# Column-index constant kept in PSUM for the one-hot compares, with the message accumulators moved to that bank and the pick banks cut from five to four

A Trainium2 kernel in raw Bass, reviewed for correctness before it was run.

## The reference

~~~python
import numpy as np
import jax
import jax.numpy as jnp
def _softmax(x, axis=-1):
    return jax.nn.softmax(x, axis=axis)
def _gelu(x):
    return jax.nn.gelu(x, approximate=True)
def _silu(x):
    return jax.nn.silu(x)
def _sigmoid(x):
    return jax.nn.sigmoid(x)
def _layernorm(x, axis=-1, eps=1e-05):
    m = jnp.mean(x, axis=axis, keepdims=True)
    v = jnp.var(x, axis=axis, keepdims=True)
    return (x - m) / jnp.sqrt(v + eps)
def _scatter_add(tgt, idx, src, axis=0):
    return tgt.at[idx].add(src)
def _segment_sum(src, seg, n):
    return jax.ops.segment_sum(src, seg, n)
kernel_name = 'mk_gnn_preln_d1_gnn_r8_5a7bb6'
def setup_inputs(seed: int=0):
    np.random.seed(seed)
    _w = jnp.asarray
    def _rec_inputs():
        import jax
        import jax.numpy as jnp
        _gk = jax.random.key(seed)
        x = 0.0001712 + 1 * jax.random.normal(jax.random.fold_in(_gk, 1), (12500, 16), jnp.float32)
        src = jax.random.randint(jax.random.fold_in(_gk, 2), (400000,), 0, 12500, jnp.int32)
        dst = jax.random.randint(jax.random.fold_in(_gk, 3), (400000,), 0, 12500, jnp.int32)
        _o = jnp.argsort(dst, stable=True)
        src = src[_o]
        dst = dst[_o]
        edge_attr_8 = 0.000714719 + 1.00021 * jax.random.normal(jax.random.fold_in(_gk, 11), (400000, 8), jnp.float32)
        return (x, src, dst, edge_attr_8)
    x, src, dst, edge_attr_8 = _rec_inputs()
    def _L0_gnn_setup():
        import jax, jax.numpy as jnp
        import numpy as np
        N_NODES = 6250
        N_EDGES = 50000
        D = 16
        E_FEAT = 8
        N_LAYERS = 3
        BN_EPS = 1e-05
        def _nnconv(x, src, dst, edge_attr, ew, eb, rw, rb):
            W = (edge_attr @ ew + eb).reshape(edge_attr.shape[0], x.shape[1], rw.shape[1])
            xj = x[src]
            msg = jnp.einsum('ei,eio->eo', xj, W)
            agg = jax.ops.segment_sum(msg, dst, num_segments=x.shape[0])
            return agg + x @ rw + rb
        def _batchnorm(x, gamma, beta):
            mean = jnp.mean(x, axis=0)
            var = jnp.mean(jnp.square(x - mean), axis=0)
            return (x - mean) * jax.lax.rsqrt(var + BN_EPS) * gamma + beta
        key = jax.random.key(seed)
        ks = jax.random.split(key, 12)
        x = jax.random.normal(ks[0], (N_NODES, D), dtype=jnp.float32)
        edge_index = jax.random.randint(ks[1], (2, N_EDGES), 0, N_NODES, dtype=jnp.int64)
        edge_attr = jax.random.normal(ks[2], (N_EDGES, E_FEAT), dtype=jnp.float32)
        s = 0.1
        edge_w = jax.random.normal(ks[3], (N_LAYERS, E_FEAT, D * D), dtype=jnp.float32) * s
        edge_b = jax.random.normal(ks[4], (N_LAYERS, D * D), dtype=jnp.float32) * s
        root_w = jax.random.normal(ks[5], (N_LAYERS, D, D), dtype=jnp.float32) * s
        root_b = jax.random.normal(ks[6], (N_LAYERS, D), dtype=jnp.float32) * s
        bn_gamma = jnp.ones((N_LAYERS - 1, D), dtype=jnp.float32)
        bn_beta = jnp.zeros((N_LAYERS - 1, D), dtype=jnp.float32)
        pred_w = jax.random.normal(ks[7], (D, D), dtype=jnp.float32) * s
        pred_b = jax.random.normal(ks[8], (D,), dtype=jnp.float32) * s
        return {'x': x, 'edge_index': edge_index, 'edge_attr': edge_attr, 'edge_w': edge_w, 'edge_b': edge_b, 'root_w': root_w, 'root_b': root_b, 'bn_gamma': bn_gamma, 'bn_beta': bn_beta, 'pred_w': pred_w, 'pred_b': pred_b}
    _L0_gnn_all = _L0_gnn_setup()
    _L0_gnn_in = {k: v for k, v in _L0_gnn_all.items() if k in ('edge_w', 'edge_b', 'root_w', 'root_b', 'bn_gamma', 'bn_beta', 'pred_w', 'pred_b')}
    del _L0_gnn_all
    return {'x': x, 'src': src, 'dst': dst, 'edge_attr_8': edge_attr_8, 'L0_gnn_edge_w': _L0_gnn_in['edge_w'], 'L0_gnn_edge_b': _L0_gnn_in['edge_b'], 'L0_gnn_root_w': _L0_gnn_in['root_w'], 'L0_gnn_root_b': _L0_gnn_in['root_b'], 'L0_gnn_bn_gamma': _L0_gnn_in['bn_gamma'], 'L0_gnn_bn_beta': _L0_gnn_in['bn_beta'], 'L0_gnn_pred_w': _L0_gnn_in['pred_w'], 'L0_gnn_pred_b': _L0_gnn_in['pred_b']}
def reference(x, src, dst, edge_attr_8, L0_gnn_edge_w, L0_gnn_edge_b, L0_gnn_root_w, L0_gnn_root_b, L0_gnn_bn_gamma, L0_gnn_bn_beta, L0_gnn_pred_w, L0_gnn_pred_b):
    import jax
    import jax.numpy as jnp
    def _L0_gnn_ref(x, edge_index, edge_attr, edge_w, edge_b, root_w, root_b, bn_gamma, bn_beta, pred_w, pred_b):
        import jax, jax.numpy as jnp
        import numpy as np
        N_NODES = 6250
        N_EDGES = 50000
        D = 16
        E_FEAT = 8
        N_LAYERS = 3
        BN_EPS = 1e-05
        def _nnconv(x, src, dst, edge_attr, ew, eb, rw, rb):
            W = (edge_attr @ ew + eb).reshape(edge_attr.shape[0], x.shape[1], rw.shape[1])
            xj = x[src]
            msg = jnp.einsum('ei,eio->eo', xj, W)
            agg = jax.ops.segment_sum(msg, dst, num_segments=x.shape[0])
            return agg + x @ rw + rb
        def _batchnorm(x, gamma, beta):
            mean = jnp.mean(x, axis=0)
            var = jnp.mean(jnp.square(x - mean), axis=0)
            return (x - mean) * jax.lax.rsqrt(var + BN_EPS) * gamma + beta
        src, dst = (edge_index[0], edge_index[1])
        h = x
        for i in range(N_LAYERS - 1):
            h = _nnconv(h, src, dst, edge_attr, edge_w[i], edge_b[i], root_w[i], root_b[i])
            h = _batchnorm(h, bn_gamma[i], bn_beta[i])
            h = jax.nn.relu(h)
        h = _nnconv(h, src, dst, edge_attr, edge_w[-1], edge_b[-1], root_w[-1], root_b[-1])
        h = jax.nn.relu(h)
        return h @ pred_w + pred_b
    edge_index = jnp.stack([src, dst])
    h = jnp.maximum(_layernorm(x, axis=-1), 0.0)
    x = x + _L0_gnn_ref(h, edge_index, edge_attr_8, L0_gnn_edge_w, L0_gnn_edge_b, L0_gnn_root_w, L0_gnn_root_b, L0_gnn_bn_gamma, L0_gnn_bn_beta, L0_gnn_pred_w, L0_gnn_pred_b)
    return x
_drawn_inputs = setup_inputs
def setup_inputs(seed=0):
    import zlib
    import numpy as np
    out = dict(_drawn_inputs(seed))
    spreads = {'L0_gnn_bn_gamma': (1.0, 0.2), 'L0_gnn_bn_beta': (0.0, 0.1)}
    factors = {'L0_gnn_root_b': 7.314}
    for name, (base, spread) in spreads.items():
        noise = np.random.default_rng([zlib.crc32(name.encode()), seed]).standard_normal(out[name].shape)
        drawn = base * np.exp(spread * noise) if base else spread * noise
        out[name] = jnp.asarray(drawn.astype(out[name].dtype))
    for name, factor in factors.items():
        out[name] = (out[name] * factor).astype(out[name].dtype)
    return out
~~~

## The kernel before

This version passed the check below.

Parts that the change does not touch are left out, as marked.

~~~python
from contextlib import ExitStack
import concourse.bass as bass
from concourse import mybir
P = 128
ALU = mybir.AluOpType
ACT = mybir.ActivationFunctionType
AX_X = mybir.AxisListType.X
F32 = mybir.dt.float32
F32R = mybir.dt.float32r
I16 = mybir.dt.int16
I32 = mybir.dt.int32
U8 = mybir.dt.uint8
TILES = 25
RUN = 5
BLOCKS = TILES // RUN
PICKED = 10
FETCHED = TILES - PICKED
FOLD = 4
FOLD_BITS = 2
BANKS = 5
SLOTS = 5
PAIR = 2
GANG = 4
SPAN = 100
SHIFTS = 4
QUAD = 4
PARTS = (slice(0, 5), slice(5, 10))
HALF = 5
KEYS = 3
TURNS = 3
BREATH = 7
TRIPLE = 3
WIN = 32
FAR_WIN = 112
NODE_P = 125
ROOM = 4
SUB = 4
EPS = 1e-5
CREDIT = SLOTS
def gnn_kernel(nc, x, src, dst, edge_attr, edge_w, edge_b, root_w, root_b, gamma, beta, pred_w, pred_b, out):
    N, D = x.shape
    E, F = edge_attr.shape
    L = edge_w.shape[0]
    FD = F * D
    GE = P * TILES
    G = E // GE
    BODIES = G // SLOTS
    PER = N // NODE_P
    CHUNKS = PER // SUB
    CN = NODE_P * SUB
    NB = G * BLOCKS
    R = -(-NB // GANG)
    QROUNDS = QUAD * BLOCKS // GANG
    FAR = -(-N // FAR_WIN)
    assert E == G * GE and G == BODIES * SLOTS and FD == P and D * (F + 1) <= 512
    assert GANG * WIN == P and QROUNDS * SPAN <= 512 and FETCHED % RUN == PICKED % RUN == 0 and NB == BLOCKS * G
    assert N == NODE_P * PER and PER == CHUNKS * SUB and CHUNKS % SLOTS == 0 and CN <= 512
    FINE = -(-N // (P * FOLD))
    SELW = FINE * D
    assert SELW <= 512
    table = nc.dram_tensor("node_table", [N, D], F32, kind="Internal").ap()
    keys = nc.dram_tensor("edge_keys", [G * PICKED, P], I16, kind="Internal").ap()
# ... lines 63 to 65 left out
    with ExitStack() as ctx:
        def sb(name, shape, dt=F32):
            return ctx.enter_context(nc.sbuf_tensor(name, shape, dt))
        def ps(name, shape):
            return ctx.enter_context(nc.psum_tensor(name, shape, F32))
        def sem(name):
            return ctx.enter_context(nc.semaphore(name))
        idx = [sb(f"idx{u}", [P, FETCHED], I32) for u in range(SLOTS)]
        ea = [sb(f"ea{u}", [P, TILES, F]) for u in range(SLOTS)]
        WIDTH = D + FD
        TAKEN = slice(FETCHED, TILES)
# ... lines 77 to 95 left out
        NODES = FOLD * SELW
# ... lines 97 to 104 left out
        GP = G * PICKED
        USED = max(PER * D, NODES)
# ... lines 107 to 139 left out
        low_id_i = sb("low_id_i", [P, FOLD], I32)
        col = sb("col", [P, P])
        row = sb("row", [P, 1])
        ident = sb("ident", [P, P])
        eps = sb("eps", [P, 1])
        z = [sb(f"z{i}", [P, D + FD]) for i in range(PAIR)]
        zT = sb("zT", [P, QROUNDS, SPAN])
        zxT = sb("zxT", [D, QROUNDS, SPAN])
        low_c = sb("low_c", [G, BLOCKS])
        ones = sb("ones", [P, P])
# ... lines 150 to 161 left out
        bn_diag = sb("bn_diag", [D, 2 * D])
        far_idx, far_ea, far_rel = (
            distance[i][:].rearrange("p a b -> p (a b)").bitcast(dt)[:, 0:n]
            for i, dt, n in ((0, I32, RUN), (1, F32, RUN * F), (2, F32, RUN)))
        far_ea = far_ea.rearrange("p (j f) -> p j f", f=F)
        far_hot = spread[:].rearrange("p a b c -> p (a b c)")[:, 0:RUN * FAR_WIN].rearrange("p (j w) -> p j w", w=FAR_WIN)
        far_z = z[0][0:FAR_WIN, :]
        far_zT = sb("far_zT", [P, FAR_WIN])
        far_zxT = sb("far_zxT", [D, FAR_WIN])
        far_col = sb("far_col", [P, 1])
        far_col_i = sb("far_col_i", [P, 1], I32)
        bank = [ps(f"bank{i}", [P, 512]) for i in range(8)]
        QUADS = -(-G // QUAD)
        p_z = [bank[i][:, 0:D + FD] for i in range(PAIR)]
        p_zT, p_zxT = bank[2][:, 0:SPAN], bank[2][0:D, SPAN:2 * SPAN]
        p_agg = [bank[2][q % GANG * WIN:q % GANG * WIN + D, q // GANG * SPAN:(q // GANG + 1) * SPAN]
                 for q in range(QROUNDS)]
        p_far, p_far_agg = bank[0][0:FAR_WIN, 0:D + FD], bank[1][0:D, 0:FAR_WIN]
        p_farT, p_farxT = bank[2][:, 0:FAR_WIN], bank[2][0:D, FAR_WIN:2 * FAR_WIN]
        p_sel = [bank[3 + i][:, 0:SELW] for i in range(BANKS)]
        p_t = [bank[i][0:NODE_P, 0:SUB * D].rearrange("p (m d) -> p m d", d=D) for i in range(TURNS)]
        WIDE = TILES * F
        p_norm = bank[6][0:NODE_P, 0:2 * D]
        p_r = [bank[i][0:D, 0:CN].rearrange("d (m p) -> d m p", m=SUB) for i in range(TURNS, 2 * TURNS)]
        p_root = [bank[TURNS + i // GANG][i % GANG * WIN:i % GANG * WIN + D, 0:CN].rearrange("d (m p) -> d m p", m=SUB)
                  for i in range(2 * GANG)]
        s_const = sem("const_loaded")
        s_dst = sem("dst_loaded")
        s_iota = sem("iota_done")
        s_v = sem("vector_step")
        s_base = sem("base_step")
        s_baseT = sem("base_step_of_tensor")
        s_flag = sem("flag_ready")
        s_ident = sem("ident_ready")
        s_var = sem("variance_ready")
        s_std = sem("std_ready")
        s_rows = sem("rows_ready")
        s_table = sem("table_written")
# ... lines 200 to 215 left out
        s_keyT = sem("keys_transposed")
        s_key16 = sem("keys_in_int16")
        s_keyd = sem("keys_written")
        s_key = [sem(f"keys_loaded{u}") for u in range(SLOTS)]
        s_nload = sem("nodes_loaded")
        s_tail = sem("tail_cleared")
        s_split = sem("upper_parts_ready")
        s_nodes = sem("nodes_split")
        s_dist = sem("distances_ready")
        s_low = sem("low_onehot_ready")
        s_pick = sem("tile_picked")
        s_taken = sem("pick_taken")
        s_mask = sem("masks_ready")
        s_xg = sem("picks_summed")
        s_xc = sem("rows_copied")
        s_hot = sem("onehot_ready")
        s_prod = sem("products_ready")
        s_seg = sem("segments_summed")
        s_merge = sem("merge_onehot_ready")
        s_z = sem("round_copied")
        s_T = sem("sums_transposed")
        s_zT = sem("transposed_copied")
        s_mm = sem("messages_ready")
        s_add = sem("messages_added")
        s_x = sem("x_loaded")
        s_out = sem("output_written")
        s_mark = sem("wait_passed")
        s_fgo = sem("far_group_begun")
        s_fload = sem("far_edges_loaded")
        s_fgath = sem("far_gathered")
        s_fprod = sem("far_products_ready")
# ... lines 247 to 265 left out
        def rounds_done(g):
            return R if g == G - 1 else BLOCKS * (g + 1) // GANG
        def rounds_of(g):
            return range(rounds_done(g - 1) if g else 0, rounds_done(g))
        def quad_rounds(q):
            return range(q * QROUNDS, min((q + 1) * QROUNDS, R))
        def landed(eng, layer, g):
            eng.wait_ge(s_gath[g % SLOTS], (layer * BODIES + g // SLOTS + 1) * 16 * FETCHED)
# ... lines 274 to 281 left out
        def _(sp):
# ... lines 283 to 289 left out
            sp.dma_start(pw[:], pred_w).then_inc(s_const, 16)
            sp.dma_start(pb[:], pred_b[None, :].to_broadcast([NODE_P, D])).then_inc(s_const, 16)
            def write_table(layer):
                sp.wait_ge(s_rows, layer + 1)
# ... lines 294 to 316 left out
            def load_keys(layer, b, u):
                sp.wait_ge(s_keyd, 16)
                sp.wait_ge(s_low, (layer * G + b * SLOTS) * 2 + (2 * u + 2 * CREDIT - 2))
                sp.dma_start(
                    key[u % KEYS][:].rearrange("p t e -> p (t e)"),
                    keys[bass.ds((b * SLOTS + u) * PICKED, PICKED), :].rearrange("(a t) e -> a (t e)", a=1)
                    .to_broadcast([P, PICKED * P])).then_inc(s_key[u], 16)
            AHEAD = 2
            def load_others(layer):
# ... lines 326 to 356 left out
        def _(pool):
# ... lines 358 to 370 left out
            def gather(layer):
                pool.wait_ge(s_table, layer * 16 + 16)
                apart(pool)
                for b in range(BODIES):
                    for u in range(SLOTS):
# ... lines 376 to 378 left out
                        for j in range(FETCHED):
                            if j == BREATH and b * SLOTS + u:
                                landed(pool, layer, b * SLOTS + u - 1)
                            pool.indirect_dma_start(
                                out=xg[u][:, j, :], out_offset=None, in_=table[:, :],
                                in_offset=bass.IndirectOffsetOnAxis(ap=idx[u][:, j:j + 1], axis=0),
                            ).then_inc(s_gath[u], 16)
                far = farthest(pool)
                with pool.If(far > WIN - 1):
                    gather_far(layer)
                pool.sem_inc(s_mark, 1)
# ... lines 390 to 392 left out
        def _(dve):
# ... lines 394 to 398 left out
            dve.sem_inc(s_dist, 1)
            for _ in range(2 * CREDIT):
                dve.sem_inc(s_low, 1)
            for _ in range(PICKED):
                dve.sem_inc(s_taken, 1)
            def clear_tail():
                nc.vector.memset(nodes_raw[:, :, N // (P * FOLD):FINE, :], 0.0).then_inc(s_tail, 1)
            for _ in range(CREDIT):
                dve.sem_inc(s_prod, 1)
                dve.sem_inc(s_add, 1)
                dve.sem_inc(s_node, 1)
            dve.wait_ge(s_iota, 2 + FOLD)
            nc.vector.tensor_scalar(low_id[:], low_id_i[:], -1.0, None, ALU.mult)
            nc.vector.memset(one[:], 1.0)
            nc.vector.tensor_copy(col[:], col_i[:])
            nc.vector.memset(eps[:], EPS)
            nc.vector.memset(agg[:, N:N + FAR_WIN], 0.0)
            nc.vector.memset(base_f[:, NB:R * GANG], float(-(1 << 14)))
            step(nc.vector.tensor_copy(row[:], row_i[:]))
            nc.vector.tensor_scalar(ident[:], col[:], row[:, 0:1], None, ALU.is_equal).then_inc(s_ident, 1)
            dve.wait_ge(s_x, 16)
            step(nc.vector.tensor_reduce(ln_m[:], x_nm, AX_X, ALU.add))
            step(nc.vector.tensor_scalar(ln_m[:], ln_m[:], 1.0 / D, None, ALU.mult))
            ln_mb = ln_m[:].unsqueeze(2).to_broadcast([NODE_P, PER, D])
            step(nc.vector.tensor_tensor(rows, x_nm, ln_mb, ALU.subtract))
            squares = (spread[0:NODE_P, :, :, :].rearrange("p a b c -> p (a b c)")[:, 0:PER * D]
                       .rearrange("p (m d) -> p m d", d=D))
            step(nc.vector.tensor_tensor(squares, rows, rows, ALU.mult))
            nc.vector.tensor_reduce(ln_v[:], squares, AX_X, ALU.add).then_inc(s_var, 1)
            dve.wait_ge(s_std, 1)
            step(nc.vector.reciprocal(ln_r[:], ln_v[:]))
            ln_rb = ln_r[:].unsqueeze(2).to_broadcast([NODE_P, PER, D])
            step(nc.vector.tensor_tensor(rows, rows, ln_rb, ALU.mult))
            clear_tail()
            nc.vector.tensor_scalar(rows, rows, 0.0, None, ALU.max).then_inc(s_rows, 1)
            dve.wait_ge(s_src, 32)
            step(nc.vector.tensor_scalar(src_int, src_pick, 7 + FOLD_BITS, None, ALU.logical_shift_right))
            step(nc.vector.tensor_copy(fine[:].rearrange("p (g j) -> p g j", g=G), src_int))
            step(nc.vector.tensor_scalar(src_int, src_pick, P * FOLD - 1, None, ALU.bitwise_and))
            nc.vector.tensor_copy(key_f, src_int).then_inc(s_keyf, 1)
            for c in range(PICKED):
                dve.wait_ge(s_keyT, c + 1)
                nc.vector.tensor_copy(key16[:, c, :], bank[c % 2][0:G, 0:P]).then_inc(s_key16, 1)
            dve.wait_ge(s_dst, 32)
            step(nc.vector.tensor_copy(dst_at, dst_at.bitcast(I32)))
# ... lines 444 to 446 left out
            dve.wait_ge(s_baseT, 1)
            nc.vector.tensor_reduce(low_c[:, 0:GANG], bank[0][0:G, 0:GANG * P].rearrange("g (c p) -> g c p", p=P), AX_X,
                                    ALU.min)
            step(nc.vector.tensor_reduce(low_c[:, GANG:BLOCKS], bank[2][0:G, 0:P], AX_X, ALU.min))
            for c in range(BLOCKS):
                last = nc.vector.tensor_scalar(low_d[:, c * G:(c + 1) * G], ident[0:G, 0:G], low_c[:, c:c + 1], None,
                                               ALU.mult)
            last.then_inc(s_base, 1)
            dve.wait_ge(s_baseT, 2)
            nc.vector.tensor_copy(base_f[:, 0:GANG * G], bank[1][:, 0:GANG * G])
            step(nc.vector.tensor_copy(base_f[:, GANG * G:NB], bank[2][:, P:P + G]))
            base_4 = base_f[:].rearrange("p (r c) -> p r c", c=GANG)
            apart_4 = apart_f.rearrange("p (r c) -> p r c", c=GANG)
# ... lines 460 to 481 left out
            def root_sums(layer):
                for c, u, n in node_chunks(dve, layer * 2 * CHUNKS):
                    dve.wait_ge(s_root, n + (1 + CREDIT))
                    nc.vector.tensor_scalar(run_of(c), p_root[c % len(p_root)], rb_all[:, bass.ds(layer, 1)], None,
                                            ALU.add).then_inc(s_node, 1)
                dve.wait_ge(s_node, (layer * 2 + 1) * CHUNKS + CREDIT)
                apart(dve)
            def segments_far(layer):
                with dve.Fori(0, NB) as n:
# ... lines 491 to 493 left out
                    nc.vector.tensor_scalar(far_rel, dst_rel[:, bass.ds(n, 1), :].rearrange("p n j -> p (n j)"),
                                            float(FAR_WIN - WIN), None, ALU.add).then_inc(s_fv, 1)
                    nc.vector.tensor_scalar(far_col[:], base_f[:, bass.ds(n, 1)], float(WIN - FAR_WIN), None,
                                            ALU.add).then_inc(s_fv, 1)
                    dve.wait_ge(s_fload, m0 * 32 + 32)
                    dve.wait_ge(s_fgath, m0 * (16 * RUN) + 16 * RUN)
                    products(x_far, x_far[:, :, 0:D], far_ea).then_inc(s_fprod, 1)
                    with dve.Fori(0, FAR) as w:
                        m = m0 * FAR + w
                        dve.wait_ge(s_fv, done + w * 3 + 2)
                        nc.vector.tensor_scalar(far_rel, far_rel, -float(FAR_WIN), None, ALU.add).then_inc(s_fv, 1)
                        nc.vector.tensor_scalar(far_col[:], far_col[:], float(FAR_WIN), float(N), ALU.add,
                                                ALU.min).then_inc(s_fv, 1)
                        dve.wait_ge(s_fv, done + w * 3 + 4)
                        onehots(far_hot, far_rel).then_inc(s_fhot, 1)
                        nc.vector.tensor_copy(far_col_i[:], far_col[:]).then_inc(s_fv, 1)
                        dve.wait_ge(s_fv, done + w * 3 + 5)
                        apart(dve)
                        base = dve.value_load(far_col_i[0:1, 0:1], min_val=0, max_val=N)
                        here = agg[:, bass.ds(base, FAR_WIN)]
                        dve.wait_ge(s_fmm, m + 1)
                        nc.vector.tensor_tensor(here, here, p_far_agg, ALU.add).then_inc(s_fadd, 1)
                        dve.wait_ge(s_fadd, m + 1)
                        apart(dve)
            def onehots(buf, rel):
                _, tiles, wide = buf.shape
                return nc.vector.tensor_tensor(
                    buf, col[:, 0:wide].unsqueeze(1).to_broadcast([P, tiles, wide]),
                    rel.unsqueeze(2).to_broadcast([P, tiles, wide]), ALU.is_equal)
            def products(buf, rows_of, features):
                tiles = buf.shape[1]
                xj = rows_of.unsqueeze(2).to_broadcast([P, tiles, F, D])
                ef = features.unsqueeze(3).to_broadcast([P, tiles, F, D])
                return nc.vector.tensor_tensor(
                    buf[:, :, D:D + FD].rearrange("p j (f d) -> p j f d", d=D), xj, ef, ALU.mult)
            def split_nodes(layer):
                dve.wait_ge(s_keyd, 16)
                dve.wait_ge(s_nload, (layer + 1) * (16 * (FOLD + 1)))
                nc.vector.tensor_scalar(nodes_cut.bitcast(I32), nodes_raw.bitcast(I32), -(1 << 12), None,
                                        ALU.bitwise_and).then_inc(s_split, 1)
                dve.wait_ge(s_split, layer + 1)
                upper, lower = (nodes[i][:].rearrange("p k d f -> p k f d") for i in (1, 0))
                nc.vector.tensor_copy(upper, nodes_cut)
                nc.vector.tensor_tensor(lower, nodes_raw, nodes_cut, ALU.subtract).then_inc(s_nodes, 1)
                dve.wait_ge(s_nodes, layer + 1)
            def compare_targets(layer, b, u):
                k = layer * G + b * SLOTS + u
                dve.wait_ge(s_seg, k + CREDIT - 1)
                n = (b * SLOTS + u) * BLOCKS
                onehots(hot[k % PAIR][:], dst_rel[:, n:n + BLOCKS, :].rearrange("p n j -> p (n j)")).then_inc(s_hot, 1)
            def set_masks(layer, b, u):
                k = layer * G + b * SLOTS + u
                g = b * SLOTS + u
                dve.wait_ge(s_taken, k * PICKED)
                nc.vector.tensor_tensor(
                    mask[k % PAIR][:], col[:, 0:FINE].unsqueeze(1).to_broadcast([P, PICKED, FINE]),
                    fine[:, g * PICKED:(g + 1) * PICKED].unsqueeze(2).to_broadcast([P, PICKED, FINE]),
                    ALU.is_equal).then_inc(s_mask, 1)
            def take_picks(layer, b, u, half):
                k = layer * G + b * SLOTS + u
                t0, t1 = PARTS[half].start, PARTS[half].stop
                dve.wait_ge(s_mask, k + 1)
                dve.wait_ge(s_xg, k * 2 + half)
                for t in range(t0, t1):
                    dve.wait_ge(s_pick, k * PICKED + t + (1 + PICKED))
                    nc.vector.tensor_tensor(
                        spread[:, t - t0, :, :],
                        mask[k % PAIR][:, t, :].unsqueeze(1).to_broadcast([P, D, FINE]),
                        p_sel[t % BANKS].rearrange("p (d f) -> p d f", d=D), ALU.mult).then_inc(s_taken, 1)
                dve.wait_ge(s_taken, k * PICKED + (t1 + PICKED))
                nc.vector.tensor_reduce(xg[u % SLOTS][:, FETCHED + t0:FETCHED + t1, :],
                                        spread[:, 0:t1 - t0, :, :], AX_X, ALU.add).then_inc(s_xg, 1)
            def multiply_picked(layer, b, u):
                k = layer * G + b * SLOTS + u
                dve.wait_ge(s_idx[u], (layer * BODIES + b) * 32 + 32)
                dve.wait_ge(s_xg, k * 2 + 2)
                dve.wait_ge(s_seg, k + CREDIT - 2)
                products(xw[k % TRIPLE][:, TAKEN, :], xg[u][:, TAKEN, :], ea[u][:, TAKEN, :])
            def multiply_fetched(layer, b, u):
                k = layer * G + b * SLOTS + u
                landed(dve, layer, b * SLOTS + u)
                here = slice(0, FETCHED)
                products(xw[k % TRIPLE][:, here, :], xg[u][:, here, :],
                         ea[u][:, here, :]).then_inc(s_prod, 1)
            def set_merges(layer, g):
                for r in rounds_of(g):
                    n = layer * R + r
                    if n >= SHIFTS:
                        dve.wait_ge(s_T, n - SHIFTS + 1)
                    nc.vector.tensor_scalar(merge[r % SHIFTS][:], col[:, 0:SPAN], slide[:, r:r + 1], None,
                                            ALU.is_equal).then_inc(s_merge, 1)
            def add_quad(layer, q):
                rounds = quad_rounds(q)
                bases = [dve.value_load(base_i[0:1, r:r + 1], min_val=0, max_val=N - 1) for r in rounds]
                dve.wait_ge(s_mm, layer * QUADS + q + 1)
                for r, base in zip(rounds, bases):
                    here = agg[:, bass.ds(base, SPAN)]
                    dve.wait_ge(s_add, layer * R + r + CREDIT)
                    nc.vector.tensor_tensor(here, here, p_agg[r % QROUNDS], ALU.add).then_inc(s_add, 1)
            def segments(layer):
                set_masks(layer, 0, 0)
                set_masks(layer, 0, 1)
                take_picks(layer, 0, 0, 0)
                take_picks(layer, 0, 0, 1)
                for b, first, last in bodies(dve):
# ... lines 599 to 604 left out
                        if another:
                            take_picks(layer, b, u + 1, 0)
                            compare_targets(layer, b, u + 1)
                            take_picks(layer, b, u + 1, 1)
                        if not (last and u >= SLOTS - 2):
                            set_masks(layer, b, u + 2)
                        if g and ends_quad(g - 1):
                            add_quad(layer, (g - 1) // QUAD)
                add_quad(layer, QUADS - 1)
                dve.wait_ge(s_add, layer * R + (R + CREDIT))
                apart(dve)
                far = farthest(dve)
                with dve.If(far > WIN - 1):
                    segments_far(layer)
                dve.sem_inc(s_mark, 1)
            dve.wait_ge(s_const, 8 * 16)
            set_weights(0)
            compare_targets(0, 0, 0)
            split_nodes(0)
            root_sums(0)
            BN_STEPS = 6
            for layer in range(L - 1):
                segments(layer)
                taken = [0]
                def link(ins):
                    taken[0] += 1
                    ins.then_inc(s_v, 1)
                    dve.wait_ge(s_v, layer * BN_STEPS + (steps[0] + taken[0]))
                dve.sem_inc(s_sum, 1)
                clear_tail()
                for c, u, n in node_chunks(dve, (layer * 2 + 1) * CHUNKS):
# ... lines 636 to 645 left out
                dve.sem_inc(s_bn, 1)
                nc.vector.tensor_scalar(bn_diag[:, 0:D], ident[0:D, 0:D], bn_a[:], None, ALU.mult)
                nc.vector.tensor_scalar(bn_diag[:, D:2 * D], ident[0:D, 0:D], bn_b[:], None,
                                        ALU.mult).then_inc(s_diag, 1)
                set_weights(layer + 1)
                dve.wait_ge(s_norm, layer + 1)
                dve.wait_ge(s_node, (layer * 2 + 2) * CHUNKS + CREDIT)
                apart(dve)
                scale, shift = (p_norm[:, i * D:(i + 1) * D].unsqueeze(1).to_broadcast([NODE_P, PER, D])
                                for i in range(2))
                link(nc.vector.tensor_tensor(rows, rows, scale, ALU.mult))
                link(nc.vector.tensor_tensor(rows, rows, shift, ALU.add))
                assert taken[0] == BN_STEPS
                nc.vector.tensor_scalar(rows, rows, 0.0, None, ALU.max).then_inc(s_rows, 1)
                compare_targets(layer + 1, 0, 0)
                root_sums(layer + 1)
# ... lines 662 to 665 left out
            for c, u, n in node_chunks(dve, (2 * L - 1) * CHUNKS):
                dve.wait_ge(s_root, n + (1 + CREDIT))
                nc.vector.tensor_tensor(rows[:, bass.ds(c * SUB, SUB), :], p_t[u % TURNS],
                                        x_nm[:, bass.ds(c * SUB, SUB), :], ALU.add).then_inc(s_node, 1)
            dve.wait_ge(s_node, 2 * L * CHUNKS + CREDIT)
            nc.vector.tensor_tensor(rows, rows, pb[:].unsqueeze(1).to_broadcast([NODE_P, PER, D]),
                                    ALU.add).then_inc(s_rows, 1)
        @block.scalar
        def _(act):
# ... lines 675 to 683 left out
            for cb in range(CHUNKS // SLOTS):
                if cb == 1:
                    act.wait_ge(s_key16, PICKED)
                    act.dma_start(keys.rearrange("(c q) p -> q c p", q=G), key16).then_inc(s_keyd, 16)
                for u in range(SLOTS):
# ... lines 689 to 700 left out
            def copy_rounds(layer, g):
                for r in rounds_of(g):
                    n = layer * R + r
                    act.wait_ge(s_seg, layer * G + g + (1 + CREDIT))
                    if n >= PAIR:
                        act.wait_ge(s_T, n - PAIR + 1)
                    nc.scalar.activation(z[r % PAIR][:], p_z[r % PAIR], ACT.Copy).then_inc(s_z, 1)
            def copy_transposed(layer, g):
                for r in rounds_of(g):
                    if r % QROUNDS == 0 and layer + r:
                        act.wait_ge(s_mm, layer * QUADS + r // QROUNDS)
                    act.wait_ge(s_T, layer * R + r + 1)
                    nc.scalar.activation(zT[:, r % QROUNDS, :], p_zT, ACT.Copy)
                    nc.scalar.activation(zxT[:, r % QROUNDS, :], p_zxT, ACT.Copy).then_inc(s_zT, 1)
            def copy_segments_far(layer):
                with act.Fori(0, NB) as n:
                    with act.Fori(0, FAR) as w:
# ... lines 718 to 722 left out
                        nc.scalar.activation(far_zxT[:], p_farxT, ACT.Copy).then_inc(s_fzT, 1)
            def compare_keys(layer, b, u, half, between=None):
                body = layer * BODIES + b + u // SLOTS
                k = layer * G + b * SLOTS + u
                u = u % SLOTS
                tiles = PARTS[half]
                act.wait_ge(s_key[u], body * 16 + 16)
                act.wait_ge(s_pick, k * PICKED + tiles.stop)
                before = k * (4 * FOLD) + half * 2 * FOLD
                act.wait_ge(s_dist, before + 1)
# ... lines 733 to 743 left out
            def copy_picked_rows(layer, b, u):
                k = layer * G + b * SLOTS + u
                act.wait_ge(s_xg, k * 2 + 2)
                act.wait_ge(s_seg, k + CREDIT - 2)
                nc.scalar.activation(xw[k % TRIPLE][:, TAKEN, 0:D], xg[u][:, TAKEN, :], ACT.Copy).then_inc(s_xc, 1)
            def copy_fetched_rows(layer, b, u):
# ... lines 750 to 773 left out
            for layer in range(L - 1):
                copy_segments(layer)
                for c, u, n in node_chunks(act, (layer * 2 + 1) * CHUNKS):
                    act.wait_ge(s_root, n + (1 + CREDIT))
                    nc.scalar.activation(rows[:, bass.ds(c * SUB, SUB), :], p_t[u % TURNS], ACT.Copy).then_inc(s_node, 1)
                act.wait_ge(s_var, layer + 2)
# ... lines 780 to 786 left out
        def _(pe):
# ... lines 788 to 795 left out
            for c in range(PICKED):
                if c >= 2:
                    pe.wait_ge(s_key16, c - 1)
                nc.tensor.transpose(bank[c % 2][0:G, 0:P], flat[:, c * G:(c + 1) * G], ident[:]).then_inc(s_keyT, 1)
            def find_bases():
                pe.wait_ge(s_key16, PICKED)
                pe.wait_ge(s_base, 1)
                for c in range(BLOCKS):
# ... lines 804 to 810 left out
                pe.wait_ge(s_base, 3)
                nc.tensor.transpose(bank[0][0:1, 0:P], far_p[:], ident[:]).then_inc(s_baseT, 1)
            for cb in range(CHUNKS // SLOTS):
                if cb == CHUNKS // SLOTS - 2:
# ... lines 815 to 824 left out
            def root_products(layer):
                pe.wait_ge(s_w, layer + 1)
                apart(pe)
                for c, u, n in node_chunks(pe, layer * 2 * CHUNKS):
                    pe.wait_ge(s_hT, layer * CHUNKS + c + 1)
                    pe.wait_ge(s_node, max(n - len(p_root) + 1, n - c) + CREDIT)
                    nc.tensor.matmul(p_root[c % len(p_root)], rw_now[:], hT[u][:], start=True, stop=True).then_inc(s_root, 1)
            root_products(0)
            def sum_tiles(g, buf, onehots):
                for j in range(RUN):
                    for a in range(BLOCKS):
                        n, t = g * BLOCKS + a, a * RUN + j
                        c = n % GANG
                        done = nc.tensor.matmul(p_z[n // GANG % PAIR][c * WIN:(c + 1) * WIN, :], onehots[:, t, :],
                                                buf[:, t, :], start=j == 0, stop=j == RUN - 1)
                return done
            def segment_sums_far(layer):
                with pe.Fori(0, NB) as n:
                    pe.wait_ge(s_fprod, layer * NB + n + 1)
                    apart(pe)
                    with pe.Fori(0, FAR) as w:
# ... lines 846 to 851 left out
                        pe.wait_ge(s_fz, m + 1)
                        nc.tensor.transpose(p_farT, far_z[:, D:D + FD], ident[0:FAR_WIN, 0:FAR_WIN])
                        nc.tensor.transpose(p_farxT, far_z[:, 0:D], ident[0:FAR_WIN, 0:FAR_WIN]).then_inc(s_fT, 1)
                        pe.wait_ge(s_fzT, m + 1)
                        nc.tensor.matmul(p_far_agg, w_now[:], far_zT[:], start=True, stop=False)
                        nc.tensor.matmul(p_far_agg, eb_now[:], far_zxT[:], start=False, stop=True).then_inc(s_fmm, 1)
            def pick(layer, b, u, t):
                k = layer * G + b * SLOTS + u
                for half, tiles in enumerate(PARTS):
                    if t == tiles.start:
                        pe.wait_ge(s_low, k * 2 + (half + 1 + 2 * CREDIT))
                before = t - BANKS if t >= BANKS else max(range(t, PICKED, BANKS)) - PICKED
                pe.wait_ge(s_taken, k * PICKED + (before + 1 + PICKED))
                for f in range(FOLD):
                    for i in (1, 0):
                        last = nc.tensor.matmul(
                            p_sel[t % BANKS], low_hot[:, f, t, :],
                            nodes[i][:, f, :, :].rearrange("p d f -> p (d f)"),
                            start=(f, i) == (0, 1), stop=(f, i) == (FOLD - 1, 0))
                last.then_inc(s_pick, 1)
            def transpose_round(layer, r):
                n = layer * R + r
                pe.wait_ge(s_z, n + 1)
                pe.wait_ge(s_merge, n + 1)
                if n:
                    pe.wait_ge(s_zT, n)
                pe.wait_ge(s_add, layer * R + r - r % QROUNDS + CREDIT)
                nc.tensor.matmul(p_zT, z[r % PAIR][:, D:D + FD], merge[r % SHIFTS][:], start=True, stop=True)
                nc.tensor.matmul(p_zxT, z[r % PAIR][:, 0:D], merge[r % SHIFTS][:], start=True, stop=True).then_inc(s_T, 1)
            def messages_of(layer, q):
                rounds = quad_rounds(q)
                count = len(rounds)
                pe.wait_ge(s_zT, layer * R + rounds[-1] + 1)
                for first in range(0, count, GANG):
                    some = range(first, min(first + GANG, count))
                    for q in some:
                        nc.tensor.matmul(p_agg[q], w_now[:], zT[:, q, :], start=True, stop=False)
                    for q in some:
                        last = nc.tensor.matmul(p_agg[q], eb_now[:], zxT[:, q, :], start=False, stop=True)
                last.then_inc(s_mm, 1)
            def segment_sums(layer):
                pe.wait_ge(s_nodes, layer + 1)
                apart(pe)
                pe.wait_ge(s_node, (layer * 2 + 1) * CHUNKS + CREDIT)
                apart(pe)
                for t in range(PICKED):
                    pick(layer, 0, 0, t)
                for b, first, last in bodies(pe):
                    for u in range(SLOTS):
                        g = b * SLOTS + u
                        k = layer * G + g
                        ended = list(rounds_of(g - 1)) if g else []
                        for t in range(PICKED):
                            if not (last and u == SLOTS - 1):
                                pick(layer, b, u + 1, t)
# ... lines 907 to 911 left out
                        pe.wait_ge(s_xc, 2 * k + 2)
                        pe.wait_ge(s_prod, k + (1 + CREDIT))
                        behind = layer * R + ((g + 1) * BLOCKS - 1) // GANG - 1
                        if behind > 0:
                            pe.wait_ge(s_z, behind)
                        sum_tiles(g, xw[k % TRIPLE], hot[k % PAIR]).then_inc(s_seg, 1)
                for r in rounds_of(G - 1):
                    transpose_round(layer, r)
                messages_of(layer, QUADS - 1)
                far = farthest(pe)
                with pe.If(far > WIN - 1):
                    segment_sums_far(layer)
                pe.sem_inc(s_mark, 1)
            for layer in range(L - 1):
                segment_sums(layer)
                pe.wait_ge(s_sum, layer + 1)
                for c, u, n in node_chunks(pe, (layer * 2 + 1) * CHUNKS):
                    pe.wait_ge(s_node, n + (CREDIT - 1))
                    apart(pe)
                    for m in range(SUB):
# ... lines 932 to 938 left out
            for c, u, n in node_chunks(pe, (2 * L - 1) * CHUNKS):
                pe.wait_ge(s_hT, L * CHUNKS + c + 1)
                pe.wait_ge(s_node, n + (CREDIT - 1))
                apart(pe)
                for m in range(SUB):
                    last = nc.tensor.matmul(p_t[u % TURNS][:, m, :], hT[u][:, m, :], pw[:], start=True, stop=True)
                last.then_inc(s_root, 1)
def kernel(**inputs):
# ... lines 947 to 959 left out
    for name, a in laid.items():
        a = _np.ascontiguousarray(a)
        arrays[f"in_{name}"] = a
        args.append(nc.dram_tensor(f"in_{name}", a.shape, _mybir.dt.from_np(a.dtype), kind="ExternalInput").ap())
    o = nc.dram_tensor("out_x", w["x"].shape, _mybir.dt.float32, kind="ExternalOutput").ap()
# ... lines 965 to 968 left out
~~~

## The change

The one-hot and mask compares on the Vector engine used to take both inputs from SBUF, which makes them contend with GpSimd for the shared SBUF read interface while it prepares gathers. The change copies the column numbers once into `p_col`, at the end of PSUM bank 7, so that each one-hot and mask compare has only one SBUF tensor input. To free the bank, the picks rotate over four banks instead of five. `p_agg` moves from bank 2 to bank 7, so the transposes no longer wait for the additions and only `messages_of` does.

~~~diff
--- before.py
+++ after.py
@@ -16,9 +16,9 @@
 PICKED = 10
 FETCHED = TILES - PICKED
 FOLD = 4
 FOLD_BITS = 2
-BANKS = 5
+BANKS = 4
 SLOTS = 5
 PAIR = 2
 GANG = 4
 SPAN = 100
@@ -173,15 +173,16 @@
         bank = [ps(f"bank{i}", [P, 512]) for i in range(8)]
         QUADS = -(-G // QUAD)
         p_z = [bank[i][:, 0:D + FD] for i in range(PAIR)]
         p_zT, p_zxT = bank[2][:, 0:SPAN], bank[2][0:D, SPAN:2 * SPAN]
-        p_agg = [bank[2][q % GANG * WIN:q % GANG * WIN + D, q // GANG * SPAN:(q // GANG + 1) * SPAN]
+        p_agg = [bank[7][q % GANG * WIN:q % GANG * WIN + D, q // GANG * SPAN:(q // GANG + 1) * SPAN]
                  for q in range(QROUNDS)]
         p_far, p_far_agg = bank[0][0:FAR_WIN, 0:D + FD], bank[1][0:D, 0:FAR_WIN]
         p_farT, p_farxT = bank[2][:, 0:FAR_WIN], bank[2][0:D, FAR_WIN:2 * FAR_WIN]
         p_sel = [bank[3 + i][:, 0:SELW] for i in range(BANKS)]
         p_t = [bank[i][0:NODE_P, 0:SUB * D].rearrange("p (m d) -> p m d", d=D) for i in range(TURNS)]
         WIDE = TILES * F
+        p_col = bank[7][:, 512 - FAR_WIN:512]
         p_norm = bank[6][0:NODE_P, 0:2 * D]
         p_r = [bank[i][0:D, 0:CN].rearrange("d (m p) -> d m p", m=SUB) for i in range(TURNS, 2 * TURNS)]
         p_root = [bank[TURNS + i // GANG][i % GANG * WIN:i % GANG * WIN + D, 0:CN].rearrange("d (m p) -> d m p", m=SUB)
                   for i in range(2 * GANG)]
@@ -227,8 +228,9 @@
         s_taken = sem("pick_taken")
         s_mask = sem("masks_ready")
         s_xg = sem("picks_summed")
         s_xc = sem("rows_copied")
+        s_col = sem("columns_in_psum")
         s_hot = sem("onehot_ready")
         s_prod = sem("products_ready")
         s_seg = sem("segments_summed")
         s_merge = sem("merge_onehot_ready")
@@ -414,8 +416,9 @@
             nc.vector.memset(eps[:], EPS)
             nc.vector.memset(agg[:, N:N + FAR_WIN], 0.0)
             nc.vector.memset(base_f[:, NB:R * GANG], float(-(1 << 14)))
             step(nc.vector.tensor_copy(row[:], row_i[:]))
+            nc.vector.tensor_copy(p_col, col[:, 0:FAR_WIN]).then_inc(s_col, 1)
             nc.vector.tensor_scalar(ident[:], col[:], row[:, 0:1], None, ALU.is_equal).then_inc(s_ident, 1)
             dve.wait_ge(s_x, 16)
             step(nc.vector.tensor_reduce(ln_m[:], x_nm, AX_X, ALU.add))
             step(nc.vector.tensor_scalar(ln_m[:], ln_m[:], 1.0 / D, None, ALU.mult))
@@ -517,9 +520,9 @@
                         apart(dve)
             def onehots(buf, rel):
                 _, tiles, wide = buf.shape
                 return nc.vector.tensor_tensor(
-                    buf, col[:, 0:wide].unsqueeze(1).to_broadcast([P, tiles, wide]),
+                    buf, p_col[:, 0:wide].unsqueeze(1).to_broadcast([P, tiles, wide]),
                     rel.unsqueeze(2).to_broadcast([P, tiles, wide]), ALU.is_equal)
             def products(buf, rows_of, features):
                 tiles = buf.shape[1]
                 xj = rows_of.unsqueeze(2).to_broadcast([P, tiles, F, D])
@@ -545,9 +548,9 @@
                 k = layer * G + b * SLOTS + u
                 g = b * SLOTS + u
                 dve.wait_ge(s_taken, k * PICKED)
                 nc.vector.tensor_tensor(
-                    mask[k % PAIR][:], col[:, 0:FINE].unsqueeze(1).to_broadcast([P, PICKED, FINE]),
+                    mask[k % PAIR][:], p_col[:, 0:FINE].unsqueeze(1).to_broadcast([P, PICKED, FINE]),
                     fine[:, g * PICKED:(g + 1) * PICKED].unsqueeze(2).to_broadcast([P, PICKED, FINE]),
                     ALU.is_equal).then_inc(s_mask, 1)
             def take_picks(layer, b, u, half):
                 k = layer * G + b * SLOTS + u
@@ -579,9 +582,9 @@
                 for r in rounds_of(g):
                     n = layer * R + r
                     if n >= SHIFTS:
                         dve.wait_ge(s_T, n - SHIFTS + 1)
-                    nc.vector.tensor_scalar(merge[r % SHIFTS][:], col[:, 0:SPAN], slide[:, r:r + 1], None,
+                    nc.vector.tensor_scalar(merge[r % SHIFTS][:], p_col[:, 0:SPAN], slide[:, r:r + 1], None,
                                             ALU.is_equal).then_inc(s_merge, 1)
             def add_quad(layer, q):
                 rounds = quad_rounds(q)
                 bases = [dve.value_load(base_i[0:1, r:r + 1], min_val=0, max_val=N - 1) for r in rounds]
@@ -616,8 +619,9 @@
                 far = farthest(dve)
                 with dve.If(far > WIN - 1):
                     segments_far(layer)
                 dve.sem_inc(s_mark, 1)
+            dve.wait_ge(s_col, 1)
             dve.wait_ge(s_const, 8 * 16)
             set_weights(0)
             compare_targets(0, 0, 0)
             split_nodes(0)
@@ -874,15 +878,15 @@
                 pe.wait_ge(s_z, n + 1)
                 pe.wait_ge(s_merge, n + 1)
                 if n:
                     pe.wait_ge(s_zT, n)
-                pe.wait_ge(s_add, layer * R + r - r % QROUNDS + CREDIT)
                 nc.tensor.matmul(p_zT, z[r % PAIR][:, D:D + FD], merge[r % SHIFTS][:], start=True, stop=True)
                 nc.tensor.matmul(p_zxT, z[r % PAIR][:, 0:D], merge[r % SHIFTS][:], start=True, stop=True).then_inc(s_T, 1)
             def messages_of(layer, q):
                 rounds = quad_rounds(q)
                 count = len(rounds)
                 pe.wait_ge(s_zT, layer * R + rounds[-1] + 1)
+                pe.wait_ge(s_add, layer * R + rounds[0] + CREDIT)
                 for first in range(0, count, GANG):
                     some = range(first, min(first + GANG, count))
                     for q in some:
                         nc.tensor.matmul(p_agg[q], w_now[:], zT[:, q, :], start=True, stop=False)
~~~

## The check

The check is the build for the chip, then a run in the instruction-level simulator with its race detector on. The run must end, and the outputs must be finite and agree with the reference within bounds. The ways it can end:

A. it passes
B. a data race: two accesses to the same memory (SBUF, PSUM or DRAM) that nothing orders, a PSUM bank conflict among them
C. a semaphore race: a wait that different increments can meet, or an increment or clear that is not ordered with a wait and can change what the wait sees
D. deadlock or hang: instructions wait on each other for ever, whether the build finds the cycle, the simulator stops, or the run times out
E. NaN or inf turns up in an output or on the way
F. wrong values: finite, but they differ from the reference by more than the check allows
G. a read of memory that was never written or still holds another tile's data, or an access out of bounds
H. the build refuses the kernel: no space, an operand or instruction that the hardware rules do not allow, or a check of the builder such as low-precision accumulation
I. the chip stops the program with an error

## The review, before the run

**Bank 7: PE writes `p_agg`, DVE reads `p_col` (least trusted).** With QROUNDS = 4·5/4 = 5, `p_agg` takes columns 0..199 of bank 7, at partitions 0, 32, 64 and 96 plus 16 rows. That is all four quadrants. `p_col` is columns 400..511 over all 128 partitions. No byte is shared, but every quadrant is. The Trainium skill's PSUM page says that two engines on one bank and quadrant at the same time collide, even at disjoint columns.

The two therefore need ordering in both directions.
- PE writes bank 7 in `messages_of`, after `wait_ge(s_zT, ...)` and the new `wait_ge(s_add, layer * R + rounds[0] + CREDIT)`.
- The `s_add` wait reaches no further in DVE's program than the additions of the previous quad.
- The `s_zT` wait reaches DVE through `s_T` and `s_merge`, so it covers reads up to `set_merges` of the quad's last round.
- It does not cover DVE's later reads of `p_col`.

Take g = 4, where quad 0 has ended. DVE runs `take_picks(.., u + 1, 0)`, `compare_targets(u + 1)`, `take_picks(.., u + 1, 1)`, `set_masks(u + 2)` and only then `add_quad`, which waits for `s_mm`.

PE's call to `messages_of` in the loop is in omitted lines, most likely after the ten picks and before `sum_tiles`. Pick 9 waits for take 5, which follows `compare_targets(u + 1)` in DVE order, so that read comes before the messages. `set_masks(u + 2)` follows take 9. It waits only on `s_taken`, which DVE itself raises. PE is free to issue the messages once pick 9 is out and `s_zT` is met.

Nothing orders `set_masks` against the matmuls. DVE finishes its last takes and a 2000-element reduce while PE waits for `s_zT` and runs ten matmuls, so an overlap in time is plausible too. If the messages were issued inside the pick loop, `compare_targets(u + 1)` would be the unordered read instead. The pattern repeats at g = 4, 8, ..., 120, which is 30 times per layer.

**`p_col` contents.** It is written once after `step(... row ...)`, so `col` is complete. `wait_ge(s_col, 1)` stands before the first compare. A matmul with `start=True` clears written-bits of the bank, not data. The older version already read `p_agg[0]` after `p_agg[4]` had started in the same quadrant. Safe, unless omitted code writes bank 7.

**Widths and operands.** Readers use WIN = 32, FINE = 25, SPAN = 100 and FAR_WIN = 112 columns, and 112 are present. Each compare has one PSUM tensor input, and the PSUM write is fp32 and aligned. Safe.

**Four pick banks.** For t = 0 the last use is tile 8, giving the wait `k*10 + 9`. For t = 1 it is tile 9, giving `k*10 + 10`. For t = 2 and 3 it is tiles 6 and 7. For t = 4 it is `k*10 + 11`, take 0 of the same group. With the ten credits on `s_taken` these are exact. Banks 3..6 are used; `p_norm` in bank 6 belongs to another phase.

**Deadlock.** Pick 4 now needs take 0 of its own group. DVE reaches take 0 after products and merges of earlier groups, none of which visibly needs pick 4. `messages_of` for quad q needs the additions of quad q−1, which DVE issues about four groups earlier. No cycle found.

**Bank 2 without the `s_add` wait.** Outside the far path it now holds only `p_zT` and `p_zxT` during the segment phase. PE waits `s_zT >= n` before overwriting what ACT reads. The node phases that use `p_t` in bank 2 are separated by `s_node`. Safe.

**`p_agg` reuse.** `layer * R + rounds[0] + CREDIT` equals all earlier additions plus the five credits, and only DVE increments `s_add`. Safe.

**Numerics.** The compares see the same fp32 integers, so values are unchanged if nothing collides.

A 18%, B 70%, C 1%, D 3%, E 1%, F 3%, G 1%, H 2%, I 1%.

Forecast: B

## The result

The version failed with a data race.

~~~text
PsumBankConflict: PSUM bank conflict (core 0): PE WRITE(bank7) and the earlier DVE READ(bank7) both use PSUM bank 7, partitions 0-31, and nothing orders them: the earlier instruction is DVE instruction #183 and engine PE is only synchronized with DVE instructions through #180. Two engines may not access one 2048-byte PSUM bank within the same 32-partition quadrant at the same time, reads included and whether or not their bytes overlap (here partitions 0-127 on DVE and 0-15 on PE): the bank is one single-ported RAM per partition and the hardware does not arbitrate. On trn2 the NEFF runs to completion and NRT reports TRAINIUM_NC_ERROR_TYPE_PSUM_COLLISION (NRT_EXEC_COMPLETED_WITH_ERR, code 1004), a colliding read can return corrupted data and a colliding Activation or DVE write is mostly dropped; measured for every pairing of a PE write, an Activation read or write and a DVE read or write in one block, clean across quadrants and across banks. Order the two with a semaphore wait, or put them on different banks. (neuron-cc's scheduler fences such pairs, in a pass concourse does not run; Tile serializes the accesses to each PSUM bank.)
Prior Instruction I-21385 : DVE TensorTensor wait:S[segments_summed]>=9 out=[dt.float32@hot1_set:[[800, 128], [1, 800]]] in=[dt.float32@bank7_set+400:[[512, 128], [0, 25], [1, 32]], dt.int16@dst_rel_set+125:[[3125, 128], [1, 25], [0, 32]]] op=AluOpType.is_equal  update:S[onehot_ready]++1
Current Instruction I-63102 :  PE Matmult wait:S[messages_added]>=5 out=[dt.float32@bank7_set:[[512, 16], [1, 100]]] in=[dt.float32@zT_set:[[500, 128], [1, 100]], dt.float32@w_now_set:[[16, 128], [1, 16]]] start_tensor_calc=True stop_tensor_calc=False tile_size=(128, 32) tile_position=(0, 0) 
~~~

## The repair

A later version passed the same check. Against the failing version:

~~~diff
--- before.py
+++ after.py
@@ -175,19 +175,18 @@
         p_z = [bank[i][:, 0:D + FD] for i in range(PAIR)]
         p_zT, p_zxT = bank[2][:, 0:SPAN], bank[2][0:D, SPAN:2 * SPAN]
         p_agg = [bank[7][q % GANG * WIN:q % GANG * WIN + D, q // GANG * SPAN:(q // GANG + 1) * SPAN]
                  for q in range(QROUNDS)]
         p_far, p_far_agg = bank[0][0:FAR_WIN, 0:D + FD], bank[1][0:D, 0:FAR_WIN]
         p_farT, p_farxT = bank[2][:, 0:FAR_WIN], bank[2][0:D, FAR_WIN:2 * FAR_WIN]
         p_sel = [bank[3 + i][:, 0:SELW] for i in range(BANKS)]
         p_t = [bank[i][0:NODE_P, 0:SUB * D].rearrange("p (m d) -> p m d", d=D) for i in range(TURNS)]
         WIDE = TILES * F
-        p_col = bank[7][:, 512 - FAR_WIN:512]
         p_norm = bank[6][0:NODE_P, 0:2 * D]
         p_r = [bank[i][0:D, 0:CN].rearrange("d (m p) -> d m p", m=SUB) for i in range(TURNS, 2 * TURNS)]
         p_root = [bank[TURNS + i // GANG][i % GANG * WIN:i % GANG * WIN + D, 0:CN].rearrange("d (m p) -> d m p", m=SUB)
                   for i in range(2 * GANG)]
         s_const = sem("const_loaded")
         s_dst = sem("dst_loaded")
         s_iota = sem("iota_done")
         s_v = sem("vector_step")
         s_base = sem("base_step")
@@ -223,19 +222,18 @@
         s_split = sem("upper_parts_ready")
         s_nodes = sem("nodes_split")
         s_dist = sem("distances_ready")
         s_low = sem("low_onehot_ready")
         s_pick = sem("tile_picked")
         s_taken = sem("pick_taken")
         s_mask = sem("masks_ready")
         s_xg = sem("picks_summed")
         s_xc = sem("rows_copied")
-        s_col = sem("columns_in_psum")
         s_hot = sem("onehot_ready")
         s_prod = sem("products_ready")
         s_seg = sem("segments_summed")
         s_merge = sem("merge_onehot_ready")
         s_z = sem("round_copied")
         s_T = sem("sums_transposed")
         s_zT = sem("transposed_copied")
         s_mm = sem("messages_ready")
         s_add = sem("messages_added")
@@ -411,19 +409,18 @@
                 dve.sem_inc(s_node, 1)
             dve.wait_ge(s_iota, 2 + FOLD)
             nc.vector.tensor_scalar(low_id[:], low_id_i[:], -1.0, None, ALU.mult)
             nc.vector.memset(one[:], 1.0)
             nc.vector.tensor_copy(col[:], col_i[:])
             nc.vector.memset(eps[:], EPS)
             nc.vector.memset(agg[:, N:N + FAR_WIN], 0.0)
             nc.vector.memset(base_f[:, NB:R * GANG], float(-(1 << 14)))
             step(nc.vector.tensor_copy(row[:], row_i[:]))
-            nc.vector.tensor_copy(p_col, col[:, 0:FAR_WIN]).then_inc(s_col, 1)
             nc.vector.tensor_scalar(ident[:], col[:], row[:, 0:1], None, ALU.is_equal).then_inc(s_ident, 1)
             dve.wait_ge(s_x, 16)
             step(nc.vector.tensor_reduce(ln_m[:], x_nm, AX_X, ALU.add))
             step(nc.vector.tensor_scalar(ln_m[:], ln_m[:], 1.0 / D, None, ALU.mult))
             ln_mb = ln_m[:].unsqueeze(2).to_broadcast([NODE_P, PER, D])
             step(nc.vector.tensor_tensor(rows, x_nm, ln_mb, ALU.subtract))
             squares = (spread[0:NODE_P, :, :, :].rearrange("p a b c -> p (a b c)")[:, 0:PER * D]
                        .rearrange("p (m d) -> p m d", d=D))
             step(nc.vector.tensor_tensor(squares, rows, rows, ALU.mult))
@@ -515,19 +512,19 @@
                         base = dve.value_load(far_col_i[0:1, 0:1], min_val=0, max_val=N)
                         here = agg[:, bass.ds(base, FAR_WIN)]
                         dve.wait_ge(s_fmm, m + 1)
                         nc.vector.tensor_tensor(here, here, p_far_agg, ALU.add).then_inc(s_fadd, 1)
                         dve.wait_ge(s_fadd, m + 1)
                         apart(dve)
             def onehots(buf, rel):
                 _, tiles, wide = buf.shape
                 return nc.vector.tensor_tensor(
-                    buf, p_col[:, 0:wide].unsqueeze(1).to_broadcast([P, tiles, wide]),
+                    buf, col[:, 0:wide].unsqueeze(1).to_broadcast([P, tiles, wide]),
                     rel.unsqueeze(2).to_broadcast([P, tiles, wide]), ALU.is_equal)
             def products(buf, rows_of, features):
                 tiles = buf.shape[1]
                 xj = rows_of.unsqueeze(2).to_broadcast([P, tiles, F, D])
                 ef = features.unsqueeze(3).to_broadcast([P, tiles, F, D])
                 return nc.vector.tensor_tensor(
                     buf[:, :, D:D + FD].rearrange("p j (f d) -> p j f d", d=D), xj, ef, ALU.mult)
             def split_nodes(layer):
                 dve.wait_ge(s_keyd, 16)
@@ -543,19 +540,19 @@
                 k = layer * G + b * SLOTS + u
                 dve.wait_ge(s_seg, k + CREDIT - 1)
                 n = (b * SLOTS + u) * BLOCKS
                 onehots(hot[k % PAIR][:], dst_rel[:, n:n + BLOCKS, :].rearrange("p n j -> p (n j)")).then_inc(s_hot, 1)
             def set_masks(layer, b, u):
                 k = layer * G + b * SLOTS + u
                 g = b * SLOTS + u
                 dve.wait_ge(s_taken, k * PICKED)
                 nc.vector.tensor_tensor(
-                    mask[k % PAIR][:], p_col[:, 0:FINE].unsqueeze(1).to_broadcast([P, PICKED, FINE]),
+                    mask[k % PAIR][:], col[:, 0:FINE].unsqueeze(1).to_broadcast([P, PICKED, FINE]),
                     fine[:, g * PICKED:(g + 1) * PICKED].unsqueeze(2).to_broadcast([P, PICKED, FINE]),
                     ALU.is_equal).then_inc(s_mask, 1)
             def take_picks(layer, b, u, half):
                 k = layer * G + b * SLOTS + u
                 t0, t1 = PARTS[half].start, PARTS[half].stop
                 dve.wait_ge(s_mask, k + 1)
                 dve.wait_ge(s_xg, k * 2 + half)
                 for t in range(t0, t1):
                     dve.wait_ge(s_pick, k * PICKED + t + (1 + PICKED))
@@ -577,19 +574,19 @@
                 landed(dve, layer, b * SLOTS + u)
                 here = slice(0, FETCHED)
                 products(xw[k % TRIPLE][:, here, :], xg[u][:, here, :],
                          ea[u][:, here, :]).then_inc(s_prod, 1)
             def set_merges(layer, g):
                 for r in rounds_of(g):
                     n = layer * R + r
                     if n >= SHIFTS:
                         dve.wait_ge(s_T, n - SHIFTS + 1)
-                    nc.vector.tensor_scalar(merge[r % SHIFTS][:], p_col[:, 0:SPAN], slide[:, r:r + 1], None,
+                    nc.vector.tensor_scalar(merge[r % SHIFTS][:], col[:, 0:SPAN], slide[:, r:r + 1], None,
                                             ALU.is_equal).then_inc(s_merge, 1)
             def add_quad(layer, q):
                 rounds = quad_rounds(q)
                 bases = [dve.value_load(base_i[0:1, r:r + 1], min_val=0, max_val=N - 1) for r in rounds]
                 dve.wait_ge(s_mm, layer * QUADS + q + 1)
                 for r, base in zip(rounds, bases):
                     here = agg[:, bass.ds(base, SPAN)]
                     dve.wait_ge(s_add, layer * R + r + CREDIT)
                     nc.vector.tensor_tensor(here, here, p_agg[r % QROUNDS], ALU.add).then_inc(s_add, 1)
@@ -614,19 +611,18 @@
                         if g and ends_quad(g - 1):
                             add_quad(layer, (g - 1) // QUAD)
                 add_quad(layer, QUADS - 1)
                 dve.wait_ge(s_add, layer * R + (R + CREDIT))
                 apart(dve)
                 far = farthest(dve)
                 with dve.If(far > WIN - 1):
                     segments_far(layer)
                 dve.sem_inc(s_mark, 1)
-            dve.wait_ge(s_col, 1)
             dve.wait_ge(s_const, 8 * 16)
             set_weights(0)
             compare_targets(0, 0, 0)
             split_nodes(0)
             root_sums(0)
             BN_STEPS = 6
             for layer in range(L - 1):
                 segments(layer)
                 taken = [0]
~~~

## Which parts matter

Each of these was run through the same check:

- only the part of the repair at lines 420 to 420 (from `nc.vector.tensor_copy(p_col, col[:, 0:FAR_WIN]).then_inc(s_col, 1)`) of the failing version: deadlocked ("DeadlockException: Deadlock detected! / simulate(): machine quiescent with 17 timeline(s) still parked — deadlock: /   core 0 I-21106: parked on SemWait { wait: SyncWait { sync_type: semaphore, id: 155, ant_name: Some("columns_in_psum"), wait_mode: sem_ge_imm, wait_value: Some(1), wait_reg: None }, receive_overhead_ns: 11 }")
- only the part of the repair at lines 524 to 524 (from `buf, p_col[:, 0:wide].unsqueeze(1).to_broadcast([P, tiles, wide]),`) of the failing version: failed with a data race, as before
- only the part of the repair at lines 552 to 552 (from `mask[k % PAIR][:], p_col[:, 0:FINE].unsqueeze(1).to_broadcast([P, PICK`) of the failing version: failed with a data race, as before
- only the part of the repair at lines 586 to 623 (from `nc.vector.tensor_scalar(merge[r % SHIFTS][:], p_col[:, 0:SPAN], slide[`) of the failing version: failed with a data race, as before
- the repair without its part at lines 184 to 184 (from `p_col = bank[7][:, 512 - FAR_WIN:512]`) of the failing version: passed the check
- the repair without its part at lines 232 to 232 (from `s_col = sem("columns_in_psum")`) of the failing version: passed the check

## Why

**The fault.** The change lets two engines use PSUM bank 7 in the same phase with no order between some of their accesses. PE writes the message sums there: `p_agg = [bank[7][q % GANG * WIN:...]`, at partitions 0, 32, 64 and 96, so in every 32-partition quadrant. DVE reads the column constant there: `p_col = bank[7][:, 512 - FAR_WIN:512]`, over all 128 partitions. No byte is shared, but a conflict is judged by bank and quadrant.

**The two instructions.** The prior one is a DVE `TensorTensor` that reads `bank7_set+400` (512 − 112 = 400) and `dst_rel_set+125`.
- `dst_rel` has RUN = 5 values per block, so 125 is block 25, and 25 / BLOCKS = group 5.
- The wait agrees: `dve.wait_ge(s_seg, k + CREDIT - 1)` with k = 5 gives 9. The output agrees too: `hot[k % PAIR]` is `hot1`.
- It is therefore `compare_targets` for group 5 of layer 0, issued while DVE handles group 4.

The current one is the first matmul of `messages_of(0, 0)`: it waits for `messages_added` >= 5 and multiplies `zT` at offset 0 by `w_now`.

**Why nothing orders them.** For quad 0 the new wait is 0·R + 0 + CREDIT = 5, which DVE's five initial credits already meet. For later quads it reaches no further in DVE's program than the additions of earlier quads. The `s_zT` wait leads back through `s_T` and `s_merge` to `set_merges` of round 4, the last round of quad 0 and of group 3. Neither reaches the compare of group 5.

PE also learns of DVE through the picks: from t = 4 on, `pick` t waits for take t − 4 of the same group. DVE issues takes 0 to 4, a reduce, then `compare_targets`. The tool says PE is synchronized through #180 while the compare is #183. If those numbers run consecutively, #180 is take 3, and PE had passed pick 7. The call to `messages_of` is in omitted lines, so that position is an inference.

**The repair.** Three lines remove the fault together: `onehots`, `set_masks` and `set_merges` read `col` in SBUF again. In the lines shown, DVE's remaining segment-phase reads of bank 7 are those of `add_quad`. They wait for `s_mm`, and the next messages wait for `s_add`, so both directions are ordered. This cures the fault. It also gives up the aim of the change, since the mask and one-hot compares have two SBUF inputs again.

**What the part runs decide.**
- Restoring only line 524, only 552, or only 586 to 623 still fails with a data race. No single reader is the whole fault.
- Removing only line 420 deadlocks. That copy carried the one increment of `s_col` that is shown. `dve.wait_ge(s_col, 1)`, later in DVE's program, then has no one to meet it, and the tool shows a timeline parked on `columns_in_psum` at 1. That line and the wait must go together.
- An unused definition of `p_col` or `s_col` does no harm: the repair passes with either one left in.

The repair keeps `BANKS = 4`, `p_agg` in bank 7 and the moved `s_add` wait, so none of these is the fault by itself.

**Not settled.** Which pair raced in the three partial runs is not printed. Restoring two of the three readers was not run. Neither was keeping `p_col` with semaphores in both directions: PE waiting for the compares before it, and later compares waiting for `s_mm`.

## On a chip

Yes, if the two overlap in time: the Trainium skill's PSUM page reports that a TensorE write and a VectorE read in one bank and quadrant raise `PSUM_COLLISION`, even at disjoint columns, that the run ends with status 1004, and that colliding reads mostly get wrong data. A damaged read here could spoil a one-hot or a merge matrix and so the sums. Whether the streams would overlap in a given run on a chip is not shown.

## The review in hindsight

The review was right. The deciding step was to count `p_agg` into all four quadrants, set `p_col` beside it over 128 partitions, and ask of each wait before the matmuls which DVE reads it covers: "It does not cover DVE's later reads of `p_col`."

Its main account named `set_masks` as the unordered read, on the estimate that the messages come "most likely after the ten picks". The tool named `compare_targets` of group 5 instead. The call sits in lines that are left out, and the review gave the other case itself: "If the messages were issued inside the pick loop, `compare_targets(u + 1)` would be the unordered read instead." It placed the first occurrence at g = 4, where the tool found it.

The sections on four pick banks, bank 2 and `p_agg` reuse agree with the repair, which keeps all three and passes.

## What to carry to other kernels

When a constant is parked in PSUM, list every engine that uses that bank while the constant is read, and compare by bank and 32-partition quadrant, not by bytes. Each reader needs order against each other engine's accesses in both directions; a wait that protects the neighbouring accumulator need not protect the constant. A wait whose value is met by initial credits orders nothing that comes after those credits. When a producer is taken out, look for the waits that its increment met: dropping only the copy here turned the race into a deadlock.
